# Start-up order of the attention projection, and the source of the constant one-rows in the key memory

A Trainium2 kernel in raw Bass, reviewed for correctness before it was run.

## The reference

~~~python
import numpy as np
import jax
import jax.numpy as jnp
def _softmax(x, axis=-1):
    return jax.nn.softmax(x, axis=axis)
def _gelu(x):
    return jax.nn.gelu(x, approximate=True)
def _silu(x):
    return jax.nn.silu(x)
def _sigmoid(x):
    return jax.nn.sigmoid(x)
def _layernorm(x, axis=-1, eps=1e-05):
    m = jnp.mean(x, axis=axis, keepdims=True)
    v = jnp.var(x, axis=axis, keepdims=True)
    return (x - m) / jnp.sqrt(v + eps)
def _scatter_add(tgt, idx, src, axis=0):
    return tgt.at[idx].add(src)
def _segment_sum(src, seg, n):
    return jax.ops.segment_sum(src, seg, n)
kernel_name = 'mk_seq_preln_d1_jaxref_r4_f66671'
def setup_inputs(seed: int=0):
    np.random.seed(seed)
    _w = jnp.asarray
    def _L0_attn_setup():
        import jax, jax.numpy as jnp
        import numpy as np
        import math
        N_HEAD = 16
        N_EMBD = 256
        HEAD_D = N_EMBD // N_HEAD
        BASE = 2500
        def rope(Y):
            d = Y.shape[-1]
            t = Y.shape[-2]
            theta = BASE ** (-2.0 * jnp.arange(d // 2, dtype=Y.dtype) / d)
            theta2 = jnp.concatenate([theta, theta], axis=0)
            pos = jnp.arange(1, t + 1, dtype=Y.dtype)
            C = pos[:, None] * theta2[None, :]
            cos, sin = (jnp.cos(C), jnp.sin(C))
            Y2 = jnp.concatenate([-Y[..., d // 2:], Y[..., :d // 2]], axis=-1)
            return Y * cos + Y2 * sin
        key = jax.random.key(seed)
        ks = jax.random.split(key, 9)
        s = 0.02
        x = jax.random.normal(ks[0], (4, 512, N_EMBD), dtype=jnp.float32)
        Wq = jax.random.normal(ks[1], (N_EMBD, N_EMBD), dtype=jnp.float32) * s
        bq = jnp.zeros((N_EMBD,), dtype=jnp.float32)
        Wk = jax.random.normal(ks[2], (N_EMBD, N_EMBD), dtype=jnp.float32) * s
        bk = jnp.zeros((N_EMBD,), dtype=jnp.float32)
        Wv = jax.random.normal(ks[3], (N_EMBD, N_EMBD), dtype=jnp.float32) * s
        bv = jnp.zeros((N_EMBD,), dtype=jnp.float32)
        Wo = jax.random.normal(ks[4], (N_EMBD, N_EMBD), dtype=jnp.float32) * s
        bo = jnp.zeros((N_EMBD,), dtype=jnp.float32)
        return {'x': x, 'Wq': Wq, 'bq': bq, 'Wk': Wk, 'bk': bk, 'Wv': Wv, 'bv': bv, 'Wo': Wo, 'bo': bo}
    _L0_attn_in = _L0_attn_setup()
    def _L0_ffn_setup():
        import jax, jax.numpy as jnp
        import numpy as np
        BLOCK = 16
        _GRID = jnp.array([0.0, 0.5, 1.0, 1.5, 2.0, 3.0, 4.0, 6.0], dtype=jnp.float32)
        _MID = jnp.array([0.25, 0.75, 1.25, 1.75, 2.5, 3.5, 5.0], dtype=jnp.float32)
        def fp4_quant_dequant(x):
            shape = x.shape
            xb = x.reshape(shape[:-1] + (shape[-1] // BLOCK, BLOCK))
            scale = jnp.max(jnp.abs(xb), axis=-1, keepdims=True) / 6.0
            scale = jnp.maximum(scale, jnp.float32(1e-12))
            xn = xb / scale
            idx = jnp.searchsorted(_MID, jnp.abs(xn))
            q = _GRID[idx] * jnp.sign(xn) * scale
            return q.reshape(shape)
        def fp4_linear(x, w):
            xq = fp4_quant_dequant(x)
            wq = fp4_quant_dequant(w)
            return jnp.einsum('bsk,nk->bsn', xq, wq)
        key = jax.random.key(seed)
        k1, k2, k3, k4 = jax.random.split(key, 4)
        H, I = (256, 704)
        x = jax.random.normal(k1, (4, 1024, H), dtype=jnp.float32)
        w_gate = jax.random.normal(k2, (I, H), dtype=jnp.float32) * 0.02
        w_up = jax.random.normal(k3, (I, H), dtype=jnp.float32) * 0.02
        w_down = jax.random.normal(k4, (H, I), dtype=jnp.float32) * 0.02
        return {'x': x, 'w_gate': w_gate, 'w_up': w_up, 'w_down': w_down}
    _L0_ffn_in = _L0_ffn_setup()
    _d = {'L0_attn_x': _L0_attn_in['x'], 'L0_attn_Wq': _L0_attn_in['Wq'], 'L0_attn_bq': _L0_attn_in['bq'], 'L0_attn_Wk': _L0_attn_in['Wk'], 'L0_attn_bk': _L0_attn_in['bk'], 'L0_attn_Wv': _L0_attn_in['Wv'], 'L0_attn_bv': _L0_attn_in['bv'], 'L0_attn_Wo': _L0_attn_in['Wo'], 'L0_attn_bo': _L0_attn_in['bo'], 'L0_ffn_w_gate': _L0_ffn_in['w_gate'], 'L0_ffn_w_up': _L0_ffn_in['w_up'], 'L0_ffn_w_down': _L0_ffn_in['w_down']}
    _x0 = _d['L0_attn_x']
    _d['L0_attn_x'] = jax.random.normal(jax.random.fold_in(jax.random.key(seed), 1), (2, 2048, 256), dtype=_x0.dtype)
    del _x0
    return _d
def reference(L0_attn_x, L0_attn_Wq, L0_attn_bq, L0_attn_Wk, L0_attn_bk, L0_attn_Wv, L0_attn_bv, L0_attn_Wo, L0_attn_bo, L0_ffn_w_gate, L0_ffn_w_up, L0_ffn_w_down):
    def _L0_attn_ref(x, Wq, bq, Wk, bk, Wv, bv, Wo, bo):
        import jax, jax.numpy as jnp
        import numpy as np
        import math
        N_HEAD = 16
        N_EMBD = 256
        HEAD_D = N_EMBD // N_HEAD
        BASE = 2500
        def rope(Y):
            d = Y.shape[-1]
            t = Y.shape[-2]
            theta = BASE ** (-2.0 * jnp.arange(d // 2, dtype=Y.dtype) / d)
            theta2 = jnp.concatenate([theta, theta], axis=0)
            pos = jnp.arange(1, t + 1, dtype=Y.dtype)
            C = pos[:, None] * theta2[None, :]
            cos, sin = (jnp.cos(C), jnp.sin(C))
            Y2 = jnp.concatenate([-Y[..., d // 2:], Y[..., :d // 2]], axis=-1)
            return Y * cos + Y2 * sin
        b, t, _ = x.shape
        def split_heads(y):
            return y.reshape(b, t, N_HEAD, HEAD_D).transpose(0, 2, 1, 3)
        q = split_heads(x @ Wq.T + bq)
        k = split_heads(x @ Wk.T + bk)
        v = split_heads(x @ Wv.T + bv)
        q, k = (rope(q), rope(k))
        scale = math.sqrt(HEAD_D)
        att = jnp.einsum('bhqd,bhkd->bhqk', q, k) / scale
        mask = jnp.tril(jnp.ones((t, t), dtype=bool))
        att = jnp.where(mask, att, -jnp.inf)
        att = jax.nn.softmax(att, axis=-1)
        y = jnp.einsum('bhqk,bhkd->bhqd', att, v)
        y = y.transpose(0, 2, 1, 3).reshape(b, t, N_EMBD)
        return y @ Wo.T + bo
    def _L0_ffn_ref(x, w_gate, w_up, w_down):
        import jax, jax.numpy as jnp
        import numpy as np
        BLOCK = 16
        _GRID = jnp.array([0.0, 0.5, 1.0, 1.5, 2.0, 3.0, 4.0, 6.0], dtype=jnp.float32)
        _MID = jnp.array([0.25, 0.75, 1.25, 1.75, 2.5, 3.5, 5.0], dtype=jnp.float32)
        def fp4_quant_dequant(x):
            shape = x.shape
            xb = x.reshape(shape[:-1] + (shape[-1] // BLOCK, BLOCK))
            scale = jnp.max(jnp.abs(xb), axis=-1, keepdims=True) / 6.0
            scale = jnp.maximum(scale, jnp.float32(1e-12))
            xn = xb / scale
            idx = jnp.searchsorted(_MID, jnp.abs(xn))
            q = _GRID[idx] * jnp.sign(xn) * scale
            return q.reshape(shape)
        def fp4_linear(x, w):
            xq = fp4_quant_dequant(x)
            wq = fp4_quant_dequant(w)
            return jnp.einsum('bsk,nk->bsn', xq, wq)
        gate = fp4_linear(x, w_gate)
        y = fp4_linear(x, w_up)
        h = jax.nn.silu(gate) * y
        return fp4_linear(h, w_down)
    x = L0_attn_x
    x = x + _L0_attn_ref(_layernorm(x, axis=-1), L0_attn_Wq, L0_attn_bq, L0_attn_Wk, L0_attn_bk, L0_attn_Wv, L0_attn_bv, L0_attn_Wo, L0_attn_bo)
    x = x + _L0_ffn_ref(_layernorm(x, axis=-1), L0_ffn_w_gate, L0_ffn_w_up, L0_ffn_w_down)
    return x
_drawn_inputs = setup_inputs
def setup_inputs(seed=0):
    import zlib
    import numpy as np
    out = dict(_drawn_inputs(seed))
    spreads = {'L0_attn_bq': (0.0, 0.8),
     'L0_attn_bk': (0.0, 0.8),
     'L0_attn_bv': (0.0, 0.3),
     'L0_attn_bo': (0.0, 0.1)}
    factors = {'L0_attn_Wq': 8.0, 'L0_attn_Wk': 8.0, 'L0_attn_Wv': 8.0}
    for name, (base, spread) in spreads.items():
        noise = np.random.default_rng([zlib.crc32(name.encode()), seed]).standard_normal(out[name].shape)
        drawn = base * np.exp(spread * noise) if base else spread * noise
        out[name] = jnp.asarray(drawn.astype(out[name].dtype))
    for name, factor in factors.items():
        out[name] = (out[name] * factor).astype(out[name].dtype)
    return out
~~~

## The kernel before

This version passed the check below.

Parts that the change does not touch are left out, as marked.

~~~python
from contextlib import ExitStack
import numpy as np
import concourse.bass as bass
from concourse import mybir
F32 = mybir.dt.float32
BF16 = mybir.dt.bfloat16
I32 = mybir.dt.int32
ALU = mybir.AluOpType
ACT = mybir.ActivationFunctionType
AX = mybir.AxisListType
P = 128
BANK = 512
HEADS, HD = 16, 16
SPLIT = 3
Q_TERMS = (0, 0, 1, 1, 0, 2)
K_TERMS = (0, 1, 0, 1, 2, 0)
TERM_ROWS = len(Q_TERMS) * HD
ROWS = TERM_ROWS + SPLIT
GROUP = 4
NGROUPS = HEADS // GROUP
MASKED = -1.0e30
LN_EPS = 1e-5
FP4_BLOCK = 16
FP4_MAX = 6.0
FP4_LEAST_SCALE = 1e-12
FP4_TIES_DOWN = 1.0 - 2.0 ** -23
EXPONENT_BITS = 0x7F800000
HALF_BIT = 0x00400000
TWO_ONES = float(np.uint32(0x3F803F80).view(np.float32))
LEAD = dict(s=0, st=0, pv=0, place=0, norm=0, a=0, c=(0, -2000), ahead=9, wst={})
HANDOVER_NS, DMA_TURN_NS, DMA_NS = 130, 550, 1600
ROUGH_NS = dict(
    act_parts=700, act_split=480, act_hT=370, act_tanh=345, act_rows=480, act_o=480, act_weight=700,
    act_xnT=265, act_yT=265, act_xT=265, act_const=160,
    dve_fp4=400, dve_silu=430, dve_ln=200, dve_xn=325, dve_qk=600, dve_split=600, dve_norm=280,
    dve_neg=90, dve_v=335, dve_x1=335, dve_out=335,
    pe_gu=1430, pe_qkv=1660, dve_const=4000, pe_down=3100, pe_hT=620, pe_wo=980, pe_parts=420, pe_o=460, pe_xT=340,
    pe_xnT=340, pe_weight=350, pe_yT=340, pe_turn=240,
    pool_fp4=700, pool_rope=950, pool_rstd=320, pool_split=1110, pool_const=3000, pool_res=690)
def preln_layer(nc, x, Wq, bq, Wk, bk, Wv, bv, Wo, bo, w_gate, w_up, w_down,
                cos_table, sin_table, eye, future_keys, past_queries, out):
    B, T, D = x.shape
    FF = w_gate.shape[0]
    TILES = T // P
    DK = D // P
    CHUNK = BANK
    NCHUNKS = T // CHUNK
    TPC = CHUNK // P
    ALL_CHUNKS = B * NCHUNKS
    DOWN = [P] * 4 + [96] * 2
    DOWN_AT = [sum(DOWN[:i]) for i in range(len(DOWN))]
    assert sum(DOWN) == FF and D == HEADS * HD and GROUP * 32 == P
    HALF = FF // 2
    PART_CHUNKS = SPLIT * 2 * DK
    PAIR = 2
    ctx = ExitStack()
    queues = {"pe": [], "act": [], "dve": [], "pool": [], "sp": []}
    semaphores, counts, waited = {}, {}, {}
    engine_at, token_at = dict.fromkeys(queues, 0), {}
    def flat_tokens(waits):
        flat = []
        for w in waits:
            flat += flat_tokens(w) if isinstance(w, (list, tuple)) and not (w and isinstance(w[0], str)) else [w]
        return flat
    def put(engine, signal, make, *waits, by=1, ns=None):
        if signal not in semaphores:
            semaphores[signal] = ctx.enter_context(nc.semaphore(signal))
            counts[signal] = 0
        flat = flat_tokens(waits)
        need = {}
        for name, value in flat:
            if waited.get((engine, name), 0) < value:
                need[name] = max(need.get(name, 0), value)
        for name, value in need.items():
            waited[(engine, name)] = value
        counts[signal] += by
        queues[engine].append((list(need.items()), make, signal, by))
        begin = max([engine_at[engine]] + [token_at[t] for t in flat])
        lasts = ROUGH_NS[signal] if ns is None else ns
        token = (signal, counts[signal])
        if engine == "sp":
            engine_at[engine], token_at[token] = begin + DMA_TURN_NS, begin + DMA_TURN_NS + DMA_NS
        else:
            engine_at[engine], token_at[token] = begin + lasts, begin + lasts + HANDOVER_NS
        return token
    def dma(engine, signal, make, *waits):
        return put(engine, signal, make, *waits, by=16, ns=0)
    with ctx:
        def sb(name, shape, dt=F32):
            return ctx.enter_context(nc.sbuf_tensor(name, shape, dt))
# ... lines 91 to 104 left out
        VW = HD + 1
        V_SLOTS = LEAD.get("v", 6)
        V = sb("V", [P, V_SLOTS, TPC, HEADS * VW + 32 - VW])
        k_mem = sb("k_mem", [P, NCHUNKS, NGROUPS, GROUP * CHUNK], BF16)
        k_rows = lambda c, g: k_mem[0:ROWS, c, g, :].rearrange("p (h t) -> p h t", h=GROUP)
        Q_SLOTS = LEAD.get("q", 4)
        q_mem = sb("q_mem", [P, Q_SLOTS, GROUP, CHUNK], BF16)
        q_rows = lambda u: q_mem[0:ROWS, u % Q_SLOTS]
        Y = sb("Y", [P, 2, TPC, D])
        NP = LEAD.get("np", 8)
        prob = sb("prob", [P, NP, CHUNK])
        piece_max = sb("piece_max", [P, 2, TPC * GROUP, NCHUNKS])
        neg_max = sb("neg_max", [P, 2, TPC * GROUP])
        neg_rest = sb("neg_rest", [P, 2, TPC * GROUP])
        max_parts = sb("max_parts", [P, 2, TPC, SPLIT, GROUP], BF16)
        max_rows = sb("max_rows", [SPLIT * GROUP, 2, CHUNK], BF16)
        attn = sb("attn", [P, CHUNK])
        row_sum_inv = sb("row_sum_inv", [P, TPC, GROUP])
        parts = sb("parts", [P, PART_CHUNKS, PAIR * P], BF16)
        parts_dram = nc.dram_tensor("parts_dram", [ALL_CHUNKS, SPLIT, 2, D, CHUNK], BF16, kind="Internal").ap()
        def carve(mem, name, **widths):
# ... lines 126 to 129 left out
            assert at <= mem.shape[1], (at, mem.shape)
            if "h" in v:
                v["act"], v["hT"], v["stage"] = v["qa"][:, 0:HALF], mem[:, 3 * D + FF:3 * D + FF + len(DOWN) * P], mem[:, 0:FF]
            return {"name": name, "view": v, "free": {view: [] for view in v}}
        A_VIEWS = dict(x=D, xn=D, xnT=D, qk=2 * D, rot=2 * D, split=SPLIT * D, stat=8, inv=1)
        C_VIEWS = dict(x=D, T=D, xn=D, h=FF, qa=FF, qb=FF, stat=8, inv=1,
                       scale=FF // FP4_BLOCK, recip=FF // FP4_BLOCK)
        N_C = 2
        a_mem = sb("a_mem", [P, sum(A_VIEWS.values())])
        c_mem = sb("c_mem", [P, N_C, sum(C_VIEWS.values())])
        a_set = carve(a_mem[:, :], "a", **A_VIEWS)
        c_sets = [carve(c_mem[:, i, :], f"c{i}", **C_VIEWS) for i in range(N_C)]
        k_spare = lambda c: k_mem[:, c].rearrange("p g n -> p (g n)").bitcast(F32)
        bank = [ctx.enter_context(nc.psum_tensor(f"bank{i}", [P, BANK], F32)) for i in range(8)]
        bank_free = [[] for _ in range(8)]
        ST_BANKS, S_BANKS, O_BANK = LEAD.get('banks', (3, 4, 7))
        spare_banks = list(range(8))
        prob_owned = [None] * NP
        jobs, now = [], [0]
        def when(*waits):
            return max([0] + [token_at[t] for t in flat_tokens(waits)])
        def start(steps, lead):
            jobs.append({"steps": steps, "at": now[0], "lead": lead, "until": None})
        def run(over):
            while not over():
                ready = [j for j in jobs if j["until"] is None or j["until"]()]
                assert ready, "no job can go on"
                job = min(ready, key=lambda j: j["at"] - j["lead"])
                if job["until"] is not None:
                    job["until"], job["at"] = None, max(job["at"], now[0])
                now[0] = max(now[0], job["at"])
                wants = next(job["steps"], "over")
                if wants == "over":
                    jobs.remove(job)
                elif callable(wants):
                    job["until"] = wants
                elif wants:
                    job["at"] = max(job["at"], when(wants))
        def take():
            k = min(spare_banks, key=lambda b_: when(bank_free[b_]))
            spare_banks.remove(k)
            return k
        def give(k, token):
            bank_free[k] = [token]
            spare_banks.append(k)
        def load(name, dst, src):
            return dma("sp", name, lambda e: e.dma_start(dst, src))
        t_ident = load("ident_loaded", ident[:, :], eye[:, :])
        def through_bank(name, fill, waits, engine, signal, drain, drain_waits, ns=None):
            yield waits
            yield lambda: spare_banks
            k = take()
            yield [waits, bank_free[k]]
            filled = put("pe", "pe_" + name, lambda e: fill(e, bank[k]), waits, bank_free[k])
            yield [filled, drain_waits]
            emptied = put(engine, signal, lambda e: drain(e, bank[k]), filled, drain_waits)
            give(k, emptied)
            return filled, emptied
        def quantise(rows, width, bufs, src, dst, *waits):
            nb = width // FP4_BLOCK
            v = bufs["view"]
            a, b = v["qa"][0:rows, 0:width], v["qb"][0:rows, 0:width]
            blocks = lambda w: w.rearrange("p (n f) -> p n f", f=FP4_BLOCK)
            per_block = lambda w: w.unsqueeze(2).broadcast_to([rows, nb, FP4_BLOCK])
            scale, recip = (v[n][0:rows, 0:nb] for n in ("scale", "recip"))
            amax = recip
            ns_dve, ns_pool = 64 + 1.04 * width, 150 + 2.0 * width
            yield list(waits)
            t = put("dve", "dve_fp4", lambda e: e.tensor_reduce(
                amax, blocks(src), AX.X, ALU.max, apply_absolute_value=True), *waits, ns=ns_dve)
            yield [t, bufs["free"]["scale"]]
            t = put("dve", "dve_fp4", lambda e: e.tensor_scalar(
                scale, amax, 1.0 / FP4_MAX, FP4_LEAST_SCALE, ALU.mult, ALU.max), t, bufs["free"]["scale"], ns=90)
            yield [t]
            t = put("dve", "dve_fp4", lambda e: e.reciprocal(recip, scale), t, ns=90)
            yield [t]
            t = put("dve", "dve_fp4", lambda e: e.scalar_tensor_tensor(
                out=blocks(a), in0=blocks(src), scalar=FP4_TIES_DOWN, in1=per_block(recip),
                op0=ALU.mult, op1=ALU.mult), t, bufs["free"]["qa"], ns=ns_dve)
            yield [t]
            t = put("dve", "dve_fp4", lambda e: e.tensor_scalar(
                b.bitcast(I32), a.bitcast(I32), EXPONENT_BITS, HALF_BIT, ALU.bitwise_and, ALU.bitwise_or),
                t, bufs["free"]["qb"], ns=ns_dve / 2)
            yield [t]
            t = put("dve", "dve_fp4", lambda e: e.tensor_scalar(
                b, b, 2.0 ** 22, 1.5 * 2.0 ** 22, ALU.mult, ALU.max), t, ns=ns_dve / 2)
            yield [t]
            t = put("pool", "pool_fp4", lambda e: e.tensor_tensor(a, a, b, ALU.add), t, ns=ns_pool)
            yield [t]
            t = put("pool", "pool_fp4", lambda e: e.tensor_tensor(a, a, b, ALU.subtract), t, ns=ns_pool)
            yield [t]
            t = put("pool", "pool_fp4", lambda e: e.tensor_tensor(
                blocks(dst), blocks(a), per_block(scale), ALU.mult), t, ns=ns_pool)
            bufs["free"]["scale"] = [t]
            return t
        def layer_norm(src, bufs, dst, *waits):
            v = bufs["view"]
            six, two, inv = v["stat"][:, 0:6], v["stat"][:, 6:8], v["inv"]
            yield list(waits)
            t = put("dve", "dve_ln", lambda e: e.bn_stats(six, src), *waits, ns=330)
            yield [t]
            t = put("dve", "dve_ln", lambda e: e.bn_aggr(two, six), t, ns=80)
            yield [t]
            t = put("pool", "pool_rstd", lambda e: e.tensor_scalar(inv, two[:, 1:2], LN_EPS, None, ALU.add), t)
            yield [t]
            t = put("pool", "pool_rstd", lambda e: e.tensor_tensor(inv, inv, minus_half[:, :], ALU.pow), t, t_power)
            yield [t, bufs["free"]["xn"]]
            t = put("dve", "dve_xn", lambda e: e.tensor_scalar(
                dst, src, two[:, 0:1], inv, ALU.subtract, ALU.mult), t, bufs["free"]["xn"])
            return t
        def to_features(src, dst, name, waits, dst_free):
            def turn(e, pb):
                for c in range(DK):
                    m = e.transpose(pb[:, c * P:(c + 1) * P], src[:, c * P:(c + 1) * P], ident[:, :])
                return m
            return (yield from through_bank(
                name, turn, waits, "act", "act_" + name,
                lambda e, pb: e.activation(dst, pb[:, 0:D], ACT.Copy), dst_free))
        def weight(src, n, width, quantised, turns, bufs, slot, name, sink):
            stage = bufs["view"][slot][0:n, 0:width]
            yield bufs["free"][slot]
            t = dma("sp", f"weight_{name}_loaded", lambda e: e.dma_start(stage, src), bufs["free"][slot])
            if quantised:
                t = yield from quantise(n, width, bufs, stage, stage, t)
            def turn(e, pb, some):
                for i, (a, m, _) in enumerate(some):
                    last = e.transpose(pb[0:m, i * P:i * P + n], stage[:, a:a + m], ident[0:n, 0:n])
                return last
            def place(e, pb, some):
                for i, (_, m, dst) in enumerate(some):
                    last = e.activation(dst, pb[0:m, i * P:i * P + n], ACT.Copy)
                return last
            for at in range(0, len(turns), 4):
                some = turns[at:at + 4]
# ... lines 264 to 269 left out
        def project_qkv(k, i, bufs):
            b, c, tile = k // NCHUNKS, k % NCHUNKS, (k % NCHUNKS) * TPC + i
            v, free = bufs["view"], bufs["free"]
            slot = k % V_SLOTS
            before = ((k - V_SLOTS) // NCHUNKS + 1) * NCHUNKS * NGROUPS
            if k >= V_SLOTS:
                yield lambda: done["pv"] >= before
            yield free["x"]
            xa = v["x"]
            t_x = dma("sp", f"x_{bufs['name']}_loaded", lambda e: e.dma_start(
                xa, x[b, tile * P:(tile + 1) * P, :]), free["x"])
            t_xn = yield from layer_norm(xa, bufs, v["xn"], t_x)
# ... lines 282 to 284 left out
            qk, rot = v["qk"], v["rot"]
            def product(e, dst, lo, width):
                for d in range(DK):
                    m = e.matmul(dst, v["xnT"][:, d * P:(d + 1) * P], WqkvT[:, d, lo:lo + width],
                                 start=(d == 0), stop=(d == DK - 1))
                return m
            yield lambda: len(placed) >= len(attention_weights)
            _, t_qk = yield from through_bank(
                "qkv", lambda e, pb: product(e, pb[:, 0:2 * D], 0, 2 * D), [t_xnT] + t_wqkv,
                "dve", "dve_qk", lambda e, pb: e.tensor_tensor(
                    qk, pb[:, 0:2 * D], qkv_bias[:, 0:2 * D], ALU.add), t_bias + free["qk"])
            v_dst = V[:, slot, i, 0:HEADS * VW].rearrange("p (h f) -> p h f", f=VW)[:, :, 0:HD]
# ... lines 297 to 304 left out
            tp, t_v = yield from through_bank(
                "qkv", lambda e, pb: product(e, pb[:, 0:D], 2 * D, D), [t_xnT] + t_wqkv,
                "dve", "dve_v", lambda e, pb: e.tensor_tensor(
                    v_dst, pb[:, 0:D].rearrange("p (h f) -> p h f", f=HD),
                    qkv_bias[:, 2 * D:3 * D].rearrange("p (h f) -> p h f", f=HD), ALU.add),
# ... lines 310 to 318 left out
            split = v["split"].bitcast(BF16)
            hi, mid, lo_ = (split[:, j * 2 * D:(j + 1) * 2 * D] for j in range(SPLIT))
            t = put("act", "act_split", lambda e: e.activation(hi, qk, ACT.Copy), t, free["split"])
            yield [t]
# ... lines 323 to 326 left out
            yield [t]
            t = put("dve", "dve_split", lambda e: e.tensor_tensor(lo_, rot, mid, ALU.subtract), t)
            free["rot"] = [t]
            pair, at = (k * TPC + i) // PAIR, (i % PAIR) * P
            yield lambda: done["pairs"] >= pair
            def turn(e, pb, c0, c1):
                for j in range(c0, c1):
                    m = e.transpose(pb[:, (j - c0) * P:(j - c0 + 1) * P], split[:, j * P:(j + 1) * P], ident_h[:, :])
                return m
            for c0, c1 in ((0, 8), (8, PART_CHUNKS)):
                tt, te = yield from through_bank(
# ... lines 338 to 344 left out
            if len(turned[pair]) == PAIR:
                t0 = (i // PAIR) * PAIR * P
                dst = parts_dram[k].rearrange("s o (d p) t -> p (s o d) t", p=P)[:, :, t0:t0 + PAIR * P]
                yield turned[pair]
                td = dma("sp", "parts_stored", lambda e: e.dma_start(dst, parts[:, :, :]), turned[pair])
                parts_free[0] = [td]
                done["pairs"] += 1
                if t0 + PAIR * P == CHUNK:
                    parts_stored[k] = td
        def feed_forward(k, i, bufs):
# ... lines 355 to 357 left out
            yield free["x"]
            t_x = dma("sp", f"x_{bufs['name']}_loaded", lambda e: e.dma_start(
                xc, x[b, tile * P:(tile + 1) * P, :]), free["x"])
            yield [y_made[k], free["T"]]
# ... lines 362 to 364 left out
            t_x = put("pool", "pool_res", lambda e: e.tensor_tensor(xc, xc, out_bias[:, :], ALU.add), t_x, t_bo)
            def product(e, dst):
                for d in range(DK):
                    m = e.matmul(dst, v["T"][:, d * P:(d + 1) * P], WoT[:, d, :],
                                 start=(d == 0), stop=(d == DK - 1))
                return m
            t_wo, t_x1 = yield from through_bank(
                "wo", lambda e, pb: product(e, pb[:, 0:D]), [t_yT] + t_weights,
# ... lines 373 to 377 left out
            def gated(hf):
                hh = v["h"][:, hf * HALF:(hf + 1) * HALF]
                def product_of(e, dst, w):
                    for d in range(DK):
                        m = e.matmul(dst, v["T"][:, d * P:(d + 1) * P], w[:, d, hf * HALF:(hf + 1) * HALF],
# ... lines 383 to 417 left out
            free["h"] = [tt]
            def down(e, dst):
                for j in range(len(DOWN)):
                    m = e.matmul(dst, v["hT"][0:DOWN[j], j * P:(j + 1) * P], WdT[0:DOWN[j], j, :],
# ... lines 422 to 500 left out
        def place_maxima(u, tm):
            c = units[u][0] % NCHUNKS
            pm, mp, mr = piece_max[:, u % 2], max_parts[:, u % 2], max_rows[:, u % 2, :]
            nm = neg_max[:, u % 2, :].rearrange("p (i h) -> p i h", h=GROUP)
            nr = neg_rest[:, u % 2, :].rearrange("p (i h) -> p i h", h=GROUP)
            yield [tm]
            t = put("dve", "dve_neg", lambda e: e.tensor_reduce(
                neg_max[:, u % 2, :], pm[:, :, 0:c + 1], AX.X, ALU.max, negate=True), tm)
            pieces_read[u] = [t]
            yield [t, mp_free[u % 2]]
            t = put("dve", "dve_neg", lambda e: e.tensor_copy(mp[:, :, 0, :], nm), t, mp_free[u % 2])
            yield [t]
            t = put("dve", "dve_neg", lambda e: e.tensor_tensor(nr, nm, mp[:, :, 0, :], ALU.subtract), t)
            yield [t]
            t = put("dve", "dve_neg", lambda e: e.tensor_copy(mp[:, :, 1, :], nr), t)
            yield [t]
            t = put("dve", "dve_neg", lambda e: e.tensor_tensor(mp[:, :, 2, :], nr, mp[:, :, 1, :], ALU.subtract), t)
            def turn(e, mb):
                for i in range(TPC):
                    m = e.transpose(mb[0:SPLIT * GROUP, i * P:(i + 1) * P], mp[:, i, :, :], ident_h[:, :])
                return m
            tt, te = yield from through_bank(
                "turn", lambda e, pb: turn(e, pb[:, :].bitcast(BF16)), [t, t_ident_h],
                "act", "act_rows", lambda e, pb: e.activation(
                    mr, pb[:, :].bitcast(BF16)[0:SPLIT * GROUP, 0:CHUNK], ACT.Copy), mr_free[u % 2])
            mp_free[u % 2] = [tt]
            yield [te]
            for p in range(SPLIT):
                td = dma("sp", f"max{u % 2}_placed", lambda e, p=p: e.dma_start(
                    q_rows(u)[TERM_ROWS + p:TERM_ROWS + p + 1, :, :], mr[p * GROUP:(p + 1) * GROUP, :]),
                    te, q_free[u % Q_SLOTS])
            mr_free[u % 2] = [td]
            unit_max[u] = td
        def probabilities():
            turn_of = 0
            in_flight = [[]] * ST_BANKS
            for u, (k, g) in enumerate(units):
                c = k % NCHUNKS
                keys_tiles = (c + 1) * TPC
                yield lambda u=u: u in unit_max
                ready = [unit_max[u], loaded[u, 0], loaded[u, 1], t_kones[c]]
                for j in range(keys_tiles):
                    off = max(0, j - c * TPC) * P
                    slots, tx = [], []
                    for h in range(GROUP):
                        p = turn_of % NP
                        masked = j >= c * TPC
# ... lines 548 to 553 left out
                        def scores(e, u=u, g=g, kb=kb, h=h, j=j, off=off, masked=masked):
                            m = e.matmul(bank[kb][:, off:CHUNK], k_rows(j // TPC, g)[:, h, (j % TPC) * P:(j % TPC + 1) * P],
                                         q_rows(u)[:, h, off:CHUNK], start=True, stop=not masked)
                            if masked:
                                m = e.matmul(bank[kb][:, off:off + P], ident_h[:, :], mask_kq[:, :],
                                             start=False, stop=True)
                            return m
                        yield waits
                        ts = put("pe", "pe_st", scores, waits, ns=0.42 * (CHUNK - off + P * masked))
                        yield [ts]
                        tx.append(put("act", "act_exp", lambda e, p=p, kb=kb, off=off: e.activation(
                            prob[:, p, off:CHUNK], bank[kb][:, off:CHUNK], ACT.Exp,
                            scale=1.0 / float(np.sqrt(HD))), ts, prob_free[p], ns=52 + 0.833 * (CHUNK - off)))
                        in_flight.append(tx[-1])
                        give(kb, tx[-1])
# ... lines 569 to 575 left out
        def values():
            O = bank[O_BANK]
            while done["pv"] < len(units):
# ... lines 579 to 588 left out
                def go(e, g=g, j=j, slots=slots, off=off, of=of, keys_tiles=keys_tiles):
                    for h in range(GROUP):
                        at = (g * GROUP + h) * VW
                        m = e.matmul(O[32 * h:32 * h + 32, off:CHUNK], V[:, of % V_SLOTS, j % TPC, at:at + 32],
                                     prob[:, slots[h], off:CHUNK],
                                     start=(j == 0), stop=(j == keys_tiles - 1), skip_group_check=True)
                    return m
                t = put("pe", "pe_pv", go, waits, ns=1.84 * (CHUNK - off))
                for p in slots:
# ... lines 598 to 600 left out
                done["pv"] += 1
                if c == NCHUNKS - 1 and g == NGROUPS - 1:
                    for s in range(V_SLOTS):
                        v_free[s] = [t]
# ... lines 605 to 607 left out
                bank_free[O_BANK] = [t_o]
                start(normalise(u, t_o), LEAD["norm"])
            spare_banks.append(O_BANK)
        def normalise(u, t_o):
            k, g = units[u]
            def turn(e, pb):
                for i in range(TPC):
                    m = e.transpose(pb[:, i * P:(i + 1) * P], attn[:, i * P:(i + 1) * P], ident[:, :])
                return m
            if k >= 2:
                yield lambda: len(y_read[k - 2]) == TPC
# ... lines 619 to 624 left out
            done["turned"] += 1
            view = bank[kb][:, :].rearrange("p (i h f) -> p i h f", h=GROUP, f=32)
            yield [tt, norm_free[0]]
            tr = put("dve", "dve_norm", lambda e: e.reciprocal(row_sum_inv[:, :, :], view[:, :, :, HD]),
                     tt, norm_free[0], ns=90)
            yield [tr]
            ty = put("dve", "dve_norm", lambda e: e.tensor_tensor(
                Y[:, k % 2, :, g * GROUP * HD:(g + 1) * GROUP * HD].rearrange("p i (h f) -> p i h f", f=HD),
                view[:, :, :, 0:HD],
                row_sum_inv[:, :, :].unsqueeze(3).broadcast_to([P, TPC, GROUP, HD]), ALU.mult),
                tr, y_read.get(k - 2, []), ns=420)
            give(kb, ty)
            norm_free[0] = [ty]
            y_made[k] = ty
            y_groups[k] = y_groups.get(k, 0) + 1
        def attention_tiles(bufs, chunks, spare=None):
            while tiles_a and tiles_a[0][0] < chunks:
                yield from project_qkv(*tiles_a.pop(0), bufs)
            if spare is not None:
                spare_free[spare] += [t for f in bufs["free"].values() for t in f]
                spare_users[spare].remove(bufs["name"])
        def ffn_tiles(bufs):
            slot = 0
            if bufs["name"] in LEAD["wst"]:
                yield lambda: done["st"] >= LEAD["wst"][bufs["name"]]
            while ffn_weights:
                yield from weight(*ffn_weights.pop(0), bufs, ("h", "stage")[slot % 2],
                                  f"{bufs['name']}_{slot % 2}", t_weights)
                slot += 1
            for name in ("x", "T", "xn"):
                bufs["free"][name] += bufs["free"]["stage"]
            yield lambda: len(placed) == n_weights
            while tiles_c:
                yield lambda: not tiles_c or y_groups.get(tiles_c[0][0], 0) == NGROUPS
                if tiles_c:
                    yield from feed_forward(*tiles_c.pop(0), bufs)
        def last_ffn_tiles(c, bufs):
            yield lambda: done["st"] == len(units)
            last = [t for g in range(NGROUPS) for t in k_free[g]]
            bufs["free"] = {name: list(last) for name in bufs["free"]}
            yield from ffn_tiles(bufs)
        def weight_loads(share, spare, slot):
            while share:
                yield from weight(*share.pop(0), spare, f"s{slot}", f"s{slot}", t_wqkv)
            spare_free[3] += t_wqkv
            spare_users[3].remove(slot)
        tiles_a = [(k, i) for k in range(ALL_CHUNKS) for i in range(TPC)]
        tiles_c = list(tiles_a)
        t_wqkv, t_weights = [], []
        attention_weights = []
        for i, w in enumerate((Wq, Wk, Wv)):
            for r in range(0, D, P):
                attention_weights.append((w[r:r + P, :], P, D, False,
                                          [(d * P, P, WqkvT[:, d, i * D + r:i * D + r + P]) for d in range(DK)]))
        ffn_weights = []
        for r in range(0, D, P):
            ffn_weights.append((Wo[r:r + P, :], P, D, False, [(d * P, P, WoT[:, d, r:r + P]) for d in range(DK)]))
        for w, wT in ((w_gate, WgT), (w_up, WuT)):
            for r in range(0, FF, P):
                m = min(P, FF - r)
                ffn_weights.append((w[r:r + m, :], m, D, True, [(d * P, P, wT[:, d, r:r + m]) for d in range(DK)]))
        for r in range(0, D, P):
            ffn_weights.append((w_down[r:r + P, :], P, FF, True,
                                [(a, m, WdT[0:m, d, r:r + P]) for d, (a, m) in enumerate(zip(DOWN_AT, DOWN))]))
        n_weights = len(attention_weights) + len(ffn_weights)
        queue_of_weights = list(attention_weights)
        t_power = put("pool", "pool_const", lambda e: e.memset(minus_half[:, :], -0.5), ns=60)
        t_vones = put("pool", "pool_const", lambda e: e.memset(V[:, :, :, :], 1.0))
        w_set = carve(k_spare(3)[:, 0:4 * D], "weights", s0=D, s1=D, s2=D, s3=D)
        spare_sets = [(2, 2, carve(k_spare(2), "a2", **A_VIEWS)),
                      (3, 2, carve(k_spare(3)[:, 4 * D:], "a3", **A_VIEWS)),
                      (1, 1, carve(k_spare(1), "a1", **A_VIEWS))]
        spare_users = {0: [], 1: ["a1"], 2: ["a2"], 3: ["a3", 0, 1, 2, 3]}
        spare_free = {c: [] for c in range(NCHUNKS)}
        for slot in range(4):
            start(weight_loads(queue_of_weights, w_set, slot), 0)
        run(lambda: not queue_of_weights)
        t_bias = [load(f"bias{i}_loaded", qkv_bias[:, i * D:(i + 1) * D], b_.partition_broadcast(P))
                  for i, b_ in enumerate((bq, bk, bv))]
        t_cos = load("cos_loaded", cos_t[:, :, :], cos_table.rearrange("(t p) f -> p t f", p=P))
        t_sin = load("sin_loaded", sin_t[:, :, :], sin_table.rearrange("(t p) f -> p t f", p=P))
        t_bo = load("bo_loaded", out_bias[:, :], bo.partition_broadcast(P))
        t_ident_h = put("act", "act_const", lambda e: e.activation(ident_h[:, :], ident[:, :], ACT.Copy), t_ident)
        mask_f = c_sets[0]["view"]["h"]
        t_mask = [load("mask_loaded0", mask_f[:, 0:P], future_keys[:, :]),
                  load("mask_loaded1", mask_f[:, P:2 * P], past_queries[:, :])]
        t_masks = put("act", "act_const", lambda e: e.activation(mask_qk[:, :], mask_f[:, 0:P], ACT.Copy), t_mask[0])
        t_masks = put("act", "act_const", lambda e: e.activation(mask_kq[:, :], mask_f[:, P:2 * P], ACT.Copy), t_mask[1])
        c_sets[0]["free"]["h"] = [t_masks]
        start(attention_tiles(a_set, ALL_CHUNKS), LEAD["a"])
        for spare, chunks, bufs in spare_sets:
            start(attention_tiles(bufs, chunks, spare), LEAD["a"])
        t_kones = {}
        def key_ones():
            for c in range(NCHUNKS):
                yield lambda: not spare_users[c]
                yield spare_free[c]
                t_kones[c] = put("dve", "dve_const", lambda e, c=c: e.memset(
                    k_mem[TERM_ROWS:ROWS, c, :, :].rearrange("p g n -> p (g n)").bitcast(F32), TWO_ONES), spare_free[c])
        start(key_ones(), 0)
        for bufs, lead in zip(c_sets, LEAD["c"]):
            start(ffn_tiles(bufs), lead)
        run(lambda: 0 in parts_stored)
        run(lambda: O_BANK in spare_banks)
        spare_banks.remove(O_BANK)
        start(deal_rows(), 0)
        start(maxima(), LEAD["s"])
        start(probabilities(), LEAD["st"])
        start(values(), LEAD["pv"])
        for c in range(3):
            start(last_ffn_tiles(c, carve(k_spare(c), f"k{c}", **C_VIEWS)), 0)
        run(lambda: not jobs)
        print('MODEL', max(engine_at.values()), {k: round(v) for k, v in engine_at.items()})
        block = ctx.enter_context(nc.Block())
        def play(engine, queue):
            for waits, make, signal, by in queue:
                for name, value in waits:
                    engine.wait_ge(semaphores[name], value)
                make(engine).then_inc(semaphores[signal], by)
        @block.sync
        def _(e):
            play(e, queues["sp"])
            for name in sorted(counts):
                if name.endswith("_stored"):
                    e.wait_ge(semaphores[name], counts[name])
        @block.gpsimd
        def _(e):
            play(e, queues["pool"])
        @block.scalar
        def _(e):
            play(e, queues["act"])
        @block.vector
        def _(e):
            play(e, queues["dve"])
        @block.tensor
        def _(e):
            play(e, queues["pe"])
_INS = ['L0_attn_x', 'L0_attn_Wq', 'L0_attn_bq', 'L0_attn_Wk', 'L0_attn_bk', 'L0_attn_Wv', 'L0_attn_bv',
        'L0_attn_Wo', 'L0_attn_bo', 'L0_ffn_w_gate', 'L0_ffn_w_up', 'L0_ffn_w_down']
def _shape_constants(T):
    theta = (2500.0 ** (-2.0 * np.arange(HD // 2) / HD)).astype(np.float32)
    angle = np.arange(1, T + 1, dtype=np.float32)[:, None] * np.concatenate([theta, theta])[None, :]
    angle = angle.astype(np.float64)
    sin = np.sin(angle)
    sin[:, :HD // 2] *= -1.0
    r = np.arange(P)
    return dict(
        cos_table=np.cos(angle).astype(np.float32),
        sin_table=sin.astype(np.float32),
        eye=np.eye(P, dtype=np.float32),
        future_keys=np.where(r[None, :] > r[:, None], MASKED, 0.0).astype(np.float32),
        past_queries=np.where(r[:, None] > r[None, :], MASKED, 0.0).astype(np.float32),
    )
def kernel(**inputs):
    import concourse.bacc as _bacc
    from concourse.bass_utils import run_bass_kernel_spmd as _run
    nc = _bacc.Bacc("TRN2", target_bir_lowering=False, num_devices=1)
    arrays, args = {}, []
    consts = _shape_constants(inputs['L0_attn_x'].shape[1])
    for name, value in [(n, inputs[n]) for n in _INS] + list(consts.items()):
        a = np.ascontiguousarray(value)
        arrays[f"in_{name}"] = a
        args.append(nc.dram_tensor(f"in_{name}", a.shape, mybir.dt.from_np(a.dtype), kind="ExternalInput").ap())
    out = nc.dram_tensor("out_0", inputs['L0_attn_x'].shape, F32, kind="ExternalOutput").ap()
    preln_layer(nc, *args, out)
    r = _run(nc, [arrays], core_ids=[0])
    return r.results[0]["out_0"]
~~~

## The change

The change shortens the start of the layer. The attention tile jobs are started before the weight loads, so that loading x, the layer norm and the transposes overlap with staging Wq, Wk and Wv. The constant rows of ones in `k_mem`, which multiply the split row maxima, now come by DMA from a small DRAM constant instead of a long memset on the vector engine. `load` takes waits, so each chunk's rows are filled once its scratch users are done.

~~~diff
--- before.py
+++ after.py
@@ -37,9 +37,9 @@
     pe_gu=1430, pe_qkv=1660, dve_const=4000, pe_down=3100, pe_hT=620, pe_wo=980, pe_parts=420, pe_o=460, pe_xT=340,
     pe_xnT=340, pe_weight=350, pe_yT=340, pe_turn=240,
     pool_fp4=700, pool_rope=950, pool_rstd=320, pool_split=1110, pool_const=3000, pool_res=690)
 def preln_layer(nc, x, Wq, bq, Wk, bk, Wv, bv, Wo, bo, w_gate, w_up, w_down,
-                cos_table, sin_table, eye, future_keys, past_queries, out):
+                cos_table, sin_table, eye, future_keys, past_queries, pairs_of_ones, out):
     B, T, D = x.shape
     FF = w_gate.shape[0]
     TILES = T // P
     DK = D // P
@@ -171,10 +171,10 @@
             return k
         def give(k, token):
             bank_free[k] = [token]
             spare_banks.append(k)
-        def load(name, dst, src):
-            return dma("sp", name, lambda e: e.dma_start(dst, src))
+        def load(name, dst, src, *waits):
+            return dma("sp", name, lambda e: e.dma_start(dst, src), *waits)
         t_ident = load("ident_loaded", ident[:, :], eye[:, :])
         def through_bank(name, fill, waits, engine, signal, drain, drain_waits, ns=None):
             yield waits
             yield lambda: spare_banks
@@ -695,8 +695,11 @@
                       (3, 2, carve(k_spare(3)[:, 4 * D:], "a3", **A_VIEWS)),
                       (1, 1, carve(k_spare(1), "a1", **A_VIEWS))]
         spare_users = {0: [], 1: ["a1"], 2: ["a2"], 3: ["a3", 0, 1, 2, 3]}
         spare_free = {c: [] for c in range(NCHUNKS)}
+        start(attention_tiles(a_set, ALL_CHUNKS), LEAD["a"])
+        for spare, chunks, bufs in spare_sets:
+            start(attention_tiles(bufs, chunks, spare), LEAD["a"])
         for slot in range(4):
             start(weight_loads(queue_of_weights, w_set, slot), 0)
         run(lambda: not queue_of_weights)
         t_bias = [load(f"bias{i}_loaded", qkv_bias[:, i * D:(i + 1) * D], b_.partition_broadcast(P))
@@ -710,18 +713,15 @@
                   load("mask_loaded1", mask_f[:, P:2 * P], past_queries[:, :])]
         t_masks = put("act", "act_const", lambda e: e.activation(mask_qk[:, :], mask_f[:, 0:P], ACT.Copy), t_mask[0])
         t_masks = put("act", "act_const", lambda e: e.activation(mask_kq[:, :], mask_f[:, P:2 * P], ACT.Copy), t_mask[1])
         c_sets[0]["free"]["h"] = [t_masks]
-        start(attention_tiles(a_set, ALL_CHUNKS), LEAD["a"])
-        for spare, chunks, bufs in spare_sets:
-            start(attention_tiles(bufs, chunks, spare), LEAD["a"])
         t_kones = {}
         def key_ones():
             for c in range(NCHUNKS):
                 yield lambda: not spare_users[c]
                 yield spare_free[c]
-                t_kones[c] = put("dve", "dve_const", lambda e, c=c: e.memset(
-                    k_mem[TERM_ROWS:ROWS, c, :, :].rearrange("p g n -> p (g n)").bitcast(F32), TWO_ONES), spare_free[c])
+                t_kones[c] = load("key_ones_loaded", k_mem[TERM_ROWS:ROWS, c, :, :].rearrange(
+                    "p g n -> p (g n)").bitcast(F32), pairs_of_ones[:, :], spare_free[c])
         start(key_ones(), 0)
         for bufs, lead in zip(c_sets, LEAD["c"]):
             start(ffn_tiles(bufs), lead)
         run(lambda: 0 in parts_stored)
@@ -773,8 +773,9 @@
         sin_table=sin.astype(np.float32),
         eye=np.eye(P, dtype=np.float32),
         future_keys=np.where(r[None, :] > r[:, None], MASKED, 0.0).astype(np.float32),
         past_queries=np.where(r[:, None] > r[None, :], MASKED, 0.0).astype(np.float32),
+        pairs_of_ones=np.full((SPLIT, NGROUPS * GROUP * BANK // 2), TWO_ONES, np.float32),
     )
 def kernel(**inputs):
     import concourse.bacc as _bacc
     from concourse.bass_utils import run_bass_kernel_spmd as _run
~~~

## The check

The check is the build for the chip, then a run in the instruction-level simulator with its race detector on. The run must end, and the outputs must be finite and agree with the reference within bounds. The ways it can end:

A. it passes
B. a data race: two accesses to the same memory (SBUF, PSUM or DRAM) that nothing orders, a PSUM bank conflict among them
C. a semaphore race: a wait that different increments can meet, or an increment or clear that is not ordered with a wait and can change what the wait sees
D. deadlock or hang: instructions wait on each other for ever, whether the build finds the cycle, the simulator stops, or the run times out
E. NaN or inf turns up in an output or on the way
F. wrong values: finite, but they differ from the reference by more than the check allows
G. a read of memory that was never written or still holds another tile's data, or an access out of bounds
H. the build refuses the kernel: no space, an operand or instruction that the hardware rules do not allow, or a check of the builder such as low-precision accumulation
I. the chip stops the program with an error

## The review, before the run

**Earlier start of the projection jobs.** `project_qkv` uses `t_bias`, and its later steps need the other constants, which are assigned only after `run(lambda: not queue_of_weights)`.

- Each tile parks at `yield lambda: len(placed) >= len(attention_weights)` before it evaluates `t_bias`.
- That run ends when the sixth weight is popped, so `placed` is at most five there. The next `run` comes after all the constants are assigned.
- `t_ident`, `t_power` and `tiles_a` already exist when the jobs start. Safe.

**Scratch overlap.** `w_set` takes floats 0–1023 of `k_spare(3)`, and a3 takes 2569 floats from 1024 on, ending at 3593 of 4096. Safe.

**Deadlock.** Every `put` waits only on tokens already emitted, and each queue plays in emission order. A blocked SP delays later loads but closes no cycle.

**Shapes and arguments.** The destination is partitions 96–98 with 4·4·512 bf16, which is 4096 fp32 each. The source is `(SPLIT, NGROUPS * GROUP * BANK // 2)` = (3, 4096) fp32. The bit pattern 0x3F803F80 survives the float round trip. `pairs_of_ones` is last in the dict and directly before `out` in the signature. Safe.

**Scratch reuse before the ones land.** The DMA waits for `spare_free[c]`, which collects every `free` list of the set, plus `t_wqkv` for chunk 3. The stat and inv views are read before the xn, xnT and split tokens, so the chain covers them. Moving the write from DVE to SP loses no visible ordering.

**Least trusted: the completion semaphore.** All four DMAs count on one semaphore, `load("key_ones_loaded", ...)`. Their tokens are 16, 32, 48 and 64, and PE waits for them one at a time through `t_kones[c]` in `ready`.

- DMA 0 has no waits. DMA 1 waits only on tokens of set a1, which takes a single chunk 0 tile.
- Those tokens are emitted before `run(lambda: 0 in parts_stored)` returns, so before `probabilities` exists. The only visible reader of `t_kones` is that job, on PE. Nothing visible makes DMA 1 start after DMA 0 has completed.
- DMA 2 follows the end of set a2, during chunk 1's projection. PE waits for 32 only when units of chunk 1 begin, so DMA 1 and DMA 2 are unordered in the same way.

The Trainium skill's page "DMA: Bandwidth & Descriptors" says a DMA's 16 increments arrive separately, that completion is not FIFO per issuing engine, and that each in-flight transfer needs its own semaphore. PE's wait for 16 can therefore be met by a mix from DMA 0 and DMA 1 while some rows of chunk 0 are still missing.

The old memset had no such problem, because `dve_const` was incremented by one engine in order. The rest of the file avoids the pattern:

- `bias{i}_loaded` and `mask_loaded0`/`mask_loaded1` are separate names.
- `x_{bufs['name']}_loaded` is reissued only after its consumer is done.
- `max{u % 2}_placed` shares three DMAs, but only the last count is awaited, and `mr_free` orders successive rounds.

In simulated time DMA 0 lands long before DMA 1 starts, so the values would probably be right. A detector that works from ordering should still object. The fix is one name per chunk, such as `f"key_ones{c}_loaded"`.

**Numerics.** Arithmetic is unchanged.

Chances: A 27, B 6, C 60, D 2, E 1, F 1, G 1, H 2, I 0.

Forecast: C

## The result

The version failed with a semaphore race.

~~~text
SemaphoreRace: PE (I-11201) waits for semaphore $126 key_ones_loaded >= 16, which can be met by SP (I-73) (incremented it to 16) and also by SP (I-178) (incremented it to 64): on hardware the wait may pass after either.
~~~

## The repair

A later version passed the same check. Against the failing version:

~~~diff
--- before.py
+++ after.py
@@ -713,19 +713,19 @@
                   load("mask_loaded1", mask_f[:, P:2 * P], past_queries[:, :])]
         t_masks = put("act", "act_const", lambda e: e.activation(mask_qk[:, :], mask_f[:, 0:P], ACT.Copy), t_mask[0])
         t_masks = put("act", "act_const", lambda e: e.activation(mask_kq[:, :], mask_f[:, P:2 * P], ACT.Copy), t_mask[1])
         c_sets[0]["free"]["h"] = [t_masks]
         t_kones = {}
         def key_ones():
             for c in range(NCHUNKS):
                 yield lambda: not spare_users[c]
                 yield spare_free[c]
-                t_kones[c] = load("key_ones_loaded", k_mem[TERM_ROWS:ROWS, c, :, :].rearrange(
+                t_kones[c] = load(f"key_ones{c}_loaded", k_mem[TERM_ROWS:ROWS, c, :, :].rearrange(
                     "p g n -> p (g n)").bitcast(F32), pairs_of_ones[:, :], spare_free[c])
         start(key_ones(), 0)
         for bufs, lead in zip(c_sets, LEAD["c"]):
             start(ffn_tiles(bufs), lead)
         run(lambda: 0 in parts_stored)
         run(lambda: O_BANK in spare_banks)
         spare_banks.remove(O_BANK)
         start(deal_rows(), 0)
         start(maxima(), LEAD["s"])
~~~

## Why

**The fault.** `key_ones` runs `for c in range(NCHUNKS)` and on every trip emits a DMA on the single name `load("key_ones_loaded", ...)`. T is 2048 and CHUNK is 512, so there are four trips. `dma` counts `by=16`, so the tokens in `t_kones` are 16, 32, 48 and 64 of one semaphore.

The message can be tied to trips by that count. The increment to 16, SP I-73, is trip `c=0`. The increment to 64, SP I-178, is trip `c=3`. The wait for `>= 16` is the token `t_kones[0]`; `ready` in `probabilities` is its only printed use.

**Why nothing orders them.** Each trip's DMA waits only for `spare_free[c]`, the tokens of the projection and weight jobs that borrowed that chunk of `k_mem`. It does not wait for the previous key-ones DMA to complete, nor for PE to have passed its wait on that DMA. The tool finds that even the fourth DMA may raise the semaphore before PE I-11201 passes.

SP plays its queue in order, and trips 1 and 2 stand between I-73 and I-178. If I-178 can be issued that early, so can they. All four transfers can therefore feed a count that PE reads as a statement about the first.

**What the count can say.** By the Trainium skill's page "DMA: Bandwidth & Descriptors", a DMA issued from SP posts only as many late increments as it uses engines, and SP adds the rest at once. The destination here has three partitions. By that page's rule this gives at most three engines, so at least 13 of the 16 arrive at issue. Two such DMAs make 26, past 16 before either has landed. This arithmetic was not run.

The version before had no such case. The four fills were DVE memsets on `dve_const`, each counting one, in the order of one compute engine.

**The repair.** Its one changed line renames the signal to `f"key_ones{c}_loaded"`. `put` then makes four semaphores, and each token is `(name, 16)`. Each semaphore is raised by one DMA alone, so a wait for 16 has one possible source. The wait in `ready` follows the new name because it carries the token.

This cures the fault rather than silencing the check. PE now waits for the transfer that fills the chunk it is about to read, and no transfers were serialised to achieve it.

**What is not enough by itself.** The repair keeps the earlier `start(attention_tiles(...))` calls, the `pairs_of_ones` constant and argument, and the `*waits` added to `load`; with these it passed. None of them is enough to cause the failure.

**Not settled.** The message does not explain why it names the fourth DMA rather than the second. No run shows whether the DMA fill without the earlier start would also have been refused. No run shows whether any value would have been wrong, and the left-out body of `maxima` may also use `t_kones`.

## On a chip

The Trainium skill's page "DMA: Bandwidth & Descriptors" reports that two in-flight DMAs on one semaphore let a wait pass on trn2 while part of the first one's data was still stale. No chip run is shown, and since the chunk 0 DMA has no waits and is issued early, the timing may rarely or never bring it about.

## The review in hindsight

The review was right, and the step that decided it was listing the tokens of the shared name as "16, 32, 48 and 64" and asking what makes DMA 1 start after DMA 0 has completed. It also gave the renaming that the repair uses.

Two steps could have gone further. It argued only about neighbours: DMA 1 against the wait for 16, then DMA 2 against the wait for 32. The tool named the increment to 64 against the wait for 16. Asking of each wait which of all later increments could come before it would have covered that pair.

It also spoke of "a mix from DMA 0 and DMA 1" without counting. The destination `k_mem[TERM_ROWS:ROWS, ...]` has `SPLIT` = 3 partitions, so most of each DMA's 16 arrives at issue, which makes the shared count weaker still.

## What to carry to other kernels

When a fill moves from a compute engine to a DMA, check its completion signal again. The order of one compute engine's increments does not carry over to DMAs: those that may be in flight together must not share a semaphore on which a partial count is awaited. For every wait on a partial count of a DMA semaphore, find what keeps each later DMA on that semaphore from being issued until the waiter has passed or the counted DMAs have completed. If nothing does, and nothing holds that DMA until the counted ones have completed either, give each transfer its own name or add such a wait. Waits that protect one transfer's destination need not order a count shared with other transfers.
